# One-hot construction on VectorE: per-tile tensor_scalar calls replaced by two wide tensor_tensor calls, with the edge weights staged in PSUM

A Trainium2 kernel in Tile, reviewed for correctness before it was run.

## The reference

~~~python
import numpy as np
import jax
import jax.numpy as jnp
def _softmax(x, axis=-1):
    return jax.nn.softmax(x, axis=axis)
def _gelu(x):
    return jax.nn.gelu(x, approximate=True)
def _silu(x):
    return jax.nn.silu(x)
def _sigmoid(x):
    return jax.nn.sigmoid(x)
def _layernorm(x, axis=-1, eps=1e-05):
    m = jnp.mean(x, axis=axis, keepdims=True)
    v = jnp.var(x, axis=axis, keepdims=True)
    return (x - m) / jnp.sqrt(v + eps)
def _scatter_add(tgt, idx, src, axis=0):
    return tgt.at[idx].add(src)
def _segment_sum(src, seg, n):
    return jax.ops.segment_sum(src, seg, n)
kernel_name = 'mk_gnn_resnorm_d1_gnn_r8_859a8e'
def setup_inputs(seed: int=0):
    np.random.seed(seed)
    _w = jnp.asarray
    def _rec_inputs():
        import jax
        import jax.numpy as jnp
        _gk = jax.random.key(seed)
        x = -0.0003713 + 1 * jax.random.normal(jax.random.fold_in(_gk, 1), (12500, 128), jnp.float32)
        src = jax.random.randint(jax.random.fold_in(_gk, 2), (200000,), 0, 12500, jnp.int32)
        dst = jax.random.randint(jax.random.fold_in(_gk, 3), (200000,), 0, 12500, jnp.int32)
        _o = jnp.argsort(dst, stable=True)
        src = src[_o]
        dst = dst[_o]
        edge_type_8 = jax.random.randint(jax.random.fold_in(_gk, 12), (200000,), 0, 8, jnp.int32)
        return (x, src, dst, edge_type_8)
    x, src, dst, edge_type_8 = _rec_inputs()
    def _L0_gnn_setup():
        import jax, jax.numpy as jnp
        import numpy as np
        N_NODES = 12500
        N_EDGES = 200000
        HIDDEN = 128
        N_REL = 8
        N_BASES = 8
        N_LAYERS = 2
        def _rgcn_conv(x, src, dst, et, basis, comp, root, bias):
            W = jnp.einsum('rb,bio->rio', comp, basis)
            xw = jnp.einsum('ni,rio->nro', x, W)
            msgs = xw[src, et]
            seg = dst * N_REL + et
            summed = jax.ops.segment_sum(msgs, seg, num_segments=N_NODES * N_REL)
            cnt = jax.ops.segment_sum(jnp.ones((msgs.shape[0],), x.dtype), seg, num_segments=N_NODES * N_REL)
            mean = summed / jnp.maximum(cnt, 1.0)[:, None]
            agg = mean.reshape(N_NODES, N_REL, HIDDEN).sum(axis=1)
            return agg + x @ root + bias
        key = jax.random.key(seed)
        ks = jax.random.split(key, 8)
        x = jax.random.normal(ks[0], (N_NODES, HIDDEN), dtype=jnp.float32)
        edge_index = jax.random.randint(ks[1], (2, N_EDGES), 0, N_NODES, dtype=jnp.int64)
        edge_type = jax.random.randint(ks[2], (N_EDGES,), 0, N_REL, dtype=jnp.int64)
        s = 1.0 / np.sqrt(HIDDEN)
        basis = jax.random.normal(ks[3], (N_LAYERS, N_BASES, HIDDEN, HIDDEN), dtype=jnp.float32) * s
        comp = jax.random.normal(ks[4], (N_LAYERS, N_REL, N_BASES), dtype=jnp.float32) * (1.0 / np.sqrt(N_BASES))
        root = jax.random.normal(ks[5], (N_LAYERS, HIDDEN, HIDDEN), dtype=jnp.float32) * s
        bias = jnp.zeros((N_LAYERS, HIDDEN), dtype=jnp.float32)
        return {'x': x, 'edge_index': edge_index, 'edge_type': edge_type, 'basis': basis, 'comp': comp, 'root': root, 'bias': bias}
    _L0_gnn_all = _L0_gnn_setup()
    _L0_gnn_in = {k: v for k, v in _L0_gnn_all.items() if k in ('basis', 'comp', 'root', 'bias')}
    del _L0_gnn_all
    return {'x': x, 'src': src, 'dst': dst, 'edge_type_8': edge_type_8, 'L0_gnn_basis': _L0_gnn_in['basis'], 'L0_gnn_comp': _L0_gnn_in['comp'], 'L0_gnn_root': _L0_gnn_in['root'], 'L0_gnn_bias': _L0_gnn_in['bias']}
def reference(x, src, dst, edge_type_8, L0_gnn_basis, L0_gnn_comp, L0_gnn_root, L0_gnn_bias):
    import jax
    import jax.numpy as jnp
    def _L0_gnn_ref(x, edge_index, edge_type, basis, comp, root, bias):
        import jax, jax.numpy as jnp
        import numpy as np
        N_NODES = 12500
        N_EDGES = 200000
        HIDDEN = 128
        N_REL = 8
        N_BASES = 8
        N_LAYERS = 2
        def _rgcn_conv(x, src, dst, et, basis, comp, root, bias):
            W = jnp.einsum('rb,bio->rio', comp, basis)
            xw = jnp.einsum('ni,rio->nro', x, W)
            msgs = xw[src, et]
            seg = dst * N_REL + et
            summed = jax.ops.segment_sum(msgs, seg, num_segments=N_NODES * N_REL)
            cnt = jax.ops.segment_sum(jnp.ones((msgs.shape[0],), x.dtype), seg, num_segments=N_NODES * N_REL)
            mean = summed / jnp.maximum(cnt, 1.0)[:, None]
            agg = mean.reshape(N_NODES, N_REL, HIDDEN).sum(axis=1)
            return agg + x @ root + bias
        src, dst = (edge_index[0], edge_index[1])
        h = x
        for l in range(N_LAYERS):
            h_new = _rgcn_conv(h, src, dst, edge_type, basis[l], comp[l], root[l], bias[l])
            h_new = jax.nn.relu(h_new)
            h = h_new + h
        return h
    edge_index = jnp.stack([src, dst])
    x = _layernorm(x + _L0_gnn_ref(x, edge_index, edge_type_8, L0_gnn_basis, L0_gnn_comp, L0_gnn_root, L0_gnn_bias), axis=-1)
    return x
_drawn_inputs = setup_inputs
def setup_inputs(seed=0):
    import zlib
    import numpy as np
    out = dict(_drawn_inputs(seed))
    spreads = {'L0_gnn_bias': (0.0, 0.1)}
    factors = {}
    for name, (base, spread) in spreads.items():
        noise = np.random.default_rng([zlib.crc32(name.encode()), seed]).standard_normal(out[name].shape)
        drawn = base * np.exp(spread * noise) if base else spread * noise
        out[name] = jnp.asarray(drawn.astype(out[name].dtype))
    for name, factor in factors.items():
        out[name] = (out[name] * factor).astype(out[name].dtype)
    return out
~~~

## The kernel before

This version passed the check below.

Parts that the change does not touch are left out, as marked.

~~~python
from contextlib import ExitStack
import concourse.bass as bass
import concourse.tile as tile
from concourse import mybir
from concourse.masks import make_identity
from concourse._compat import with_exitstack
F32 = mybir.dt.float32
F16 = mybir.dt.float16
I32 = mybir.dt.int32
U8 = mybir.dt.uint8
BF16 = mybir.dt.bfloat16
AF = mybir.ActivationFunctionType
ALU = mybir.AluOpType
AX = mybir.AxisListType
PSUM = bass.MemoryType.PSUM
DRAM = bass.MemoryType.DRAM
P_MAX = 128
@with_exitstack
def general_path(
    ctx: ExitStack,
    tc: tile.TileContext,
    x: bass.AP,
# ... lines 23 to 30 left out
):
    nc = tc.nc
    P = 128
    N, D = x.shape
    E = src.shape[0]
    L, NB = basis.shape[0], basis.shape[1]
    R = comp.shape[1]
    NT = (N + P - 1) // P
    G = 4
    NACC = 2
    T = -(-E // (P * G)) * G
    NG = T // G
    FULL = E // T
    TAIL = E - FULL * T
    ROWS = NT * P * R
    SPARE = N * R + R
    assert SPARE + P <= ROWS and D == P and FULL == P - 1 and R * NT <= 1024
    const = ctx.enter_context(tc.tile_pool(name="g_const", bufs=1))
    dram = ctx.enter_context(tc.tile_pool(name="g_dram", bufs=1, space=DRAM))
    src_i = const.tile([P, T], I32, name="src_i")
    key_f = const.tile([P, T], F32, name="key_f")
    lo_h = const.tile([P, T], F16, name="lo_h")
    hk_f = const.tile([P, T], F32, name="hk_f")
    pad0 = 96
    with tc.tile_pool(name="g_edges", bufs=1) as ep:
        dst_i = ep.tile([P, T], I32, name="dst_i")
        et_i = ep.tile([P, T], I32, name="et_i")
# ... lines 58 to 62 left out
        ia = ep.tile([P, T], I32, name="ia")
        fa = ep.tile([P, T], F32, name="fa")
        etf = ep.tile([P, T], F32, name="etf")
# ... lines 66 to 70 left out
        ib = ep.tile([P, T], I32, name="ib")
        fb = ep.tile([P, T], F32, name="fb")
# ... lines 73 to 75 left out
    ident = const.tile([P, P], F32, name="ident")
    make_identity(nc, ident)
    jmp = const.tile([P, P], I32, name="jmp")
    nc.gpsimd.iota(jmp, pattern=[[1, P]], base=0, channel_multiplier=-1)
    earlier = const.tile([P, P], F32, name="earlier")
    nc.vector.tensor_scalar(earlier, jmp, 0.0, None, op0=ALU.is_lt)
    lo_io = const.tile([P, P], F16, name="lo_io")
    nc.gpsimd.iota(lo_io, pattern=[[1, P]], base=0, channel_multiplier=0,
                   allow_small_or_imprecise_dtypes=True)
    hk_io = const.tile([P, NT * R], F16, name="hk_io")
    nc.gpsimd.iota(hk_io, pattern=[[1, NT * R]], base=0, channel_multiplier=0,
                   allow_small_or_imprecise_dtypes=True)
    spare = const.tile([P, 1], F32, name="spare")
    nc.gpsimd.iota(spare, pattern=[[0, 1]], base=SPARE, channel_multiplier=1,
                   allow_small_or_imprecise_dtypes=True)
    eps = const.tile([P, 1], F32, name="eps")
    nc.vector.memset(eps, 1e-5)
    FREE = ROWS * D // P
    ZC = FREE // 14
    accs = [[dram.tile([ROWS, D], F32, name=f"acc{l}_{i}") for i in range(NACC)] for l in range(L)]
    h1_d = dram.tile([N, D], F32, name="h1_d")
# ... lines 97 to 101 left out
    w_sb = const.tile([P, L, R + 1, D], F32, name="w_sb")
    bias_sb = const.tile([P, L, D], F32, name="bias_sb")
    x_sb = const.tile([P, NT, D], F32, name="x_sb")
    h1_sb = const.tile([P, NT, D], F32, name="h1_sb")
    inv = const.tile([P, NT * R], F32, name="inv")
    idx = const.tile([P, T], I32, name="idx")
    def weights():
        with tc.tile_pool(name="g_wload", bufs=1) as wp:
            comp_sb = wp.tile([P, L * R * NB], F32, name="comp_sb")
# ... lines 111 to 114 left out
            for l in range(L):
                b_sb = wp.tile([P, NB, D], F32, name="b_sb")
# ... lines 117 to 126 left out
        NF = N // P
# ... lines 128 to 132 left out
    def edges(l, table, cnt):
        AHEAD = 3
        with ExitStack() as es:
            gp = es.enter_context(tc.tile_pool(name=f"g_gp{l}", bufs=AHEAD + 2))
            wk = es.enter_context(tc.tile_pool(name=f"g_wk{l}", bufs=2))
            pk_p = es.enter_context(tc.tile_pool(name=f"g_pk{l}", bufs=3, space=PSUM))
            pa_p = es.enter_context(tc.tile_pool(name=f"g_pa{l}", bufs=3, space=PSUM))
            rows = {}
            def gather(g):
                rows[g] = gp.tile([P, G, D], F32, name="rows")
# ... lines 143 to 149 left out
            for g in range(NG):
                ts = slice(g * G, (g + 1) * G)
                pk = pk_p.tile([P, G, P], F32, name="pk")
# ... lines 153 to 155 left out
                same = wk.tile([P, G, P], F32, name="same", bufs=3)
                nc.vector.tensor_tensor(same, pk, key_f[:, ts].unsqueeze(2).to_broadcast([P, G, P]),
                                        op=ALU.is_equal)
                if l == 0:
                    dup = wk.tile([P, G, P], F32, name="dup")
                    nc.vector.tensor_tensor(dup, same, earlier[:, None, :].to_broadcast([P, G, P]),
                                            op=ALU.mult)
                    n_dup = wk.tile([P, G], F32, name="n_dup")
                    nc.vector.tensor_reduce(n_dup, dup, axis=AX.X, op=ALU.max)
                    off = wk.tile([P, G], F32, name="off")
# ... lines 166 to 168 left out
                    lo1 = wk.tile([P, G, P], F16, name="lo1")
# ... lines 170 to 172 left out
                    hk1 = wk.tile([P, G, NT * R], F16, name="hk1")
# ... lines 174 to 183 left out
                pa = pa_p.tile([P, G, D], F32, name="pa")
                for j in range(G):
                    nc.tensor.matmul(pa[:, j, :], same[:, j, :], xg[:, j, :], start=True, stop=True)
                sums = gp.tile([P, G, D], F32, name="sums")
# ... lines 188 to 196 left out
    def nodes(l, h_sb):
        last = l == L - 1
        with ExitStack() as es:
            sp = es.enter_context(tc.tile_pool(name=f"g_sp{l}", bufs=2))
            wk = es.enter_context(tc.tile_pool(name=f"g_nw{l}", bufs=2))
            pt_p = es.enter_context(tc.tile_pool(name=f"g_pt{l}", bufs=2, space=PSUM))
            po_p = es.enter_context(tc.tile_pool(name=f"g_po{l}", bufs=2, space=PSUM))
            for nt in range(NT):
# ... lines 205 to 207 left out
                for i in range(NACC):
                    si = sp.tile([P, R * D], F32, name=f"s{i}")
# ... lines 210 to 212 left out
                diag = wk.tile([P, R, P], F32, name="diag")
# ... lines 214 to 216 left out
                mT = wk.tile([P, R + 1, P], F32, name="mT")
                for r0 in range(0, R + 1, 4):
                    r1 = min(r0 + 4, R + 1)
                    pt = pt_p.tile([P, 4, P], F32, name=f"pt{r0}", bufs=2)
# ... lines 221 to 228 left out
                po = po_p.tile([P, D], F32, name="po")
                for r in range(R + 1):
                    nc.tensor.matmul(po[:n], mT[:, r, :n], w_sb[:, l, r, :], start=(r == 0), stop=(r == R))
                y = wk.tile([P, D], F32, name="y")
                nc.vector.tensor_add(y[:n], po[:n], bias_sb[:n, l, :])
                h_new = wk.tile([P, D], F32, name="h_new") if last else h1_sb[:, nt, :]
# ... lines 235 to 239 left out
                v = wk.tile([P, D], F32, name="v")
                nc.vector.tensor_add(v[:n], h_new[:n], x_sb[:n, nt, :])
                st = wk.tile([P, nc.vector.BN_STATS_DIM], F32, name="st")
                nc.vector.bn_stats(st[:n], v[:n])
                mv = wk.tile([P, nc.vector.BN_AGGR_DIM], F32, name="mv")
                nc.vector.bn_aggr(mv[:n], st[:n])
                rs = wk.tile([P, 1], F32, name="rs")
                nc.scalar.activation(rs[:n], mv[:n, 1:2], AF.Sqrt, bias=eps[:n])
                nc.vector.reciprocal(rs[:n], rs[:n])
                o = wk.tile([P, D], F32, name="o")
                nc.vector.tensor_scalar(o[:n], v[:n], mv[:n, 0:1], rs[:n], op0=ALU.subtract, op1=ALU.mult)
                nc.scalar.dma_start(out[n0:n0 + n, :], o[:n])
    with tc.tile_pool(name="g_cntp", bufs=1, space=PSUM) as cp:
        cnt = cp.tile([P, 2, 512], F32, name="cnt")
        with tc.tile_pool(name="g_zp", bufs=1) as zp:
            zeros = zp.tile([P, ZC], F32, name="zeros")
# ... lines 256 to 267 left out
class Plan:
    def __init__(self, tc, lanes):
        nc = tc.nc
        self.engines = {"PE": nc.tensor, "ACT": nc.scalar, "DVE": nc.vector, "POOL": nc.gpsimd, "SP": nc.sync}
        self.sems = {e: tc.alloc_semaphore(f"s_{e}") for e in self.engines}
        self.lanes = {}
        for kind, n in lanes.items():
            for i in range(n):
                self.sems[kind, i] = tc.alloc_semaphore(f"s_{kind}{i}")
# ... lines 277 to 365 left out
class Ring:
    def __init__(self, pool, n, shape, dtype, name):
        self.name, self.at = name, 0
        self.tiles = n if pool is None else [pool.tile(shape, dtype, name=f"{name}{i}") for i in range(n)]
# ... lines 370 to 387 left out
):
    nc = tc.nc
    P = 128
    N, D = x.shape
    E = src.shape[0]
    L, NB = basis.shape[0], basis.shape[1]
    R = comp.shape[1]
    NT = (N + P - 1) // P
    K = P // R
    T = -(-E // P)
    LAST = E - (T - 1) * P
    B = -(-T // P)
    BF = T // P
    TL = T - BF * P
    Q = 8
    NQ = -(-T // Q)
    G = 8
    NG = -(-T // G)
    GB = P // G
    HALO = 48
    C = P + 2 * HALO
    W = P + HALO
    S4 = 4
    AHEAD = 5
    CLOSE = 2
    LATE = 6
    H = R // 2
    S = 8
    GN = P * S
    NX = -(-N // GN)
    HA = 24
    FIRST = 10
    TABLE = 50
    SOLO = 50
    FLAG = 100
    SOON = 16
    DONE = NT - 4
    FULL = NQ - 4
    CAP = 32
    NW = 76
    BU = P // CAP
    NGR = NT // 3
    SIZE = [3] * (NGR - NT % 3) + [4] * (NT % 3)
    FIRST_OF = [sum(SIZE[:g]) for g in range(NGR)]
    NTL = NGR // BU
    TU = 2
    NU = NTL // TU
    GU = TU * BU
    SEG = R * NW // 2
    EVERY = 3
    TURN = 4
    LATER = NT - 6
    FROM = 1
    ROUTED = list(range(FROM + 7 * EVERY // NU + 1, 192, EVERY))
    NR = len(ROUTED)
    SORT = 96
    RC, RL = 16, 32
    SINGLES = [("SP", 0, range(191, NQ * Q - 80, 56))]
    SINGLE = {(l, t): (i, k) for i, (_, l, ts) in enumerate(SINGLES) for k, t in enumerate(ts)}
    LISTED = (14, NQ - 24)
# ... lines 448 to 453 left out
    const = ctx.enter_context(tc.tile_pool(name="const", bufs=1))
    dram = ctx.enter_context(tc.tile_pool(name="dram", bufs=1, space=DRAM))
    psum = ctx.enter_context(tc.tile_pool(name="psum", bufs=1, space=PSUM))
    def keep(shape, dtype, name):
        return const.tile(shape, dtype, name=name)
    y_d = dram.tile([N * R, D], F32, name="y_d")
    w_d = dram.tile([L, R * D, D], F32, name="w_d")
    h_d = dram.tile([NT, D, P], F32, name="h_d")
# ... lines 462 to 519 left out
    NV = NR * Q
# ... lines 521 to 567 left out
    bank = psum.tile([P, 4 * P], I32, name="cols")
    cols = bank[:, :P].bitcast(F16)
    key_p = bank[:, P:P + 2 * W].bitcast(F16).rearrange("p (b c) -> p b c", b=4)
    s_b = [(psum.tile([P, 4, P], F32, name=f"s{i}"), ("ps", i)) for i in range(2)]
    y_full = (psum.tile([P, 4, P], F32, name="y"), ("py", 0))
    y_b = [(y_full[0][:, 0, :], y_full[1])]
    po_b = [(psum.tile([P, 4, P], F32, name=f"po{i}"), ("po", i)) for i in range(2)]
    pt_b = (psum.tile([P, 4, P], F32, name="pt"), ("pt", 0))
    ct_b = (psum.tile([P, 4, P], F32, name="ct"), ("ct", 0))
# ... lines 577 to 589 left out
    off_d = [dram.tile([len(ts), P], I32, name=f"off_d{i}") for i, (_, _, ts) in enumerate(SINGLES)]
# ... lines 591 to 608 left out
    def vcopy(out_t, in_t, reads, writes):
        vec(lambda: nc.vector.tensor_copy(out_t, in_t), reads, writes)
    def in_turn(emits):
        def emit():
            for e in emits:
# ... lines 614 to 659 left out
    def single(l, t):
# ... lines 661 to 664 left out
        return hw_b[e][k % 2], [("hw_" + e, k % 2, c) for c in range(P // RC)]
    def singles_in(l, i0, i1):
        return [single(l, i) for i in range(i0, i1) if (l, i) in SINGLE]
    def gather(l, q):
# ... lines 669 to 684 left out
        fixes = l == 1 and q == SOON // Q
        def some(i0, i1):
            def emit():
                ins = []
# ... lines 689 to 708 left out
        else:
            plan.add("POOL", some(i0, i0 + n), reads,
                     [cell + (0,), cell + (1,)] + (fix_rows_c if fixes else []), lane="gq",
                     n=n + fixes - len(singles_in(l, i0, i0 + n)), after=after)
    def gather_left(i):
        t, c = left_rows_b[i % len(left_rows_b)]
# ... lines 715 to 719 left out
    def gathers(l, o):
        if o + AHEAD < NQ - LATE:
            gather(l, o + AHEAD)
        elif NQ - LATE <= o + CLOSE < NQ:
            gather(l, o + CLOSE)
        return o + CLOSE == NQ - 1
    def mixers():
        for op, val, a, f in ((ALU.logical_shift_right, 4, "p_b", "p_bf"), (ALU.bitwise_and, K - 1, "p_r", "p_rf")):
            vec(lambda op=op, val=val, a=a: nc.vector.tensor_single_scalar(small[a], part, val, op=op), ["part"], [a])
            vec(lambda a=a, f=f: nc.vector.tensor_copy(small[f], small[a]), [a], [f])
        vec(lambda: nc.vector.tensor_scalar(pick[:, :NB], iota_f[:, :NB], small["p_bf"], None, op0=ALU.is_equal),
            ["iota", "p_bf"], ["pick0"])
        vec(lambda: nc.vector.tensor_scalar(pick[:, NB:NB + K], iota_f[:, :K], small["p_rf"], None, op0=ALU.is_equal),
            ["iota", "p_rf"], ["pick1"])
        c3 = comp_sb.rearrange("p (m b) -> p m b", b=NB)
        vec(lambda: nc.vector.tensor_tensor(c3, c3, pick[:, None, :NB].to_broadcast([P, L * R, NB]), op=ALU.mult),
            ["pick0"], ["comp"])
        vec(lambda: nc.vector.tensor_reduce(mix, c3, axis=AX.X, op=ALU.add), ["comp"], ["mix"])
        vec(lambda: nc.vector.tensor_tensor(mixer, mix.unsqueeze(2).to_broadcast([P, L * R, K]),
                                            pick[:, None, NB:NB + K].to_broadcast([P, L * R, K]), op=ALU.mult),
            ["mix", "pick1"], ["mixer"])
    def weights(l, banks):
# ... lines 742 to 754 left out
    def blocks(a, b0, b1, c0, c1):
        return bass.AP(tensor=a.tensor, offset=a.offset + b0 * P * P + c0,
                       ap=[[P, P], [P * P, b1 - b0], [1, c1 - c0]])
    groups = [(0, 1)] + [(b, min(b + 4, B)) for b in range(1, B, 4)]
    def load_ends(b0, b1):
        for q, a, t, nm in (("ACT", dst, dx, "dx"), ("SP", et, ex, "ex")):
            load(t[:, b0:min(b1, BF), :], blocks(a, b0, min(b1, BF), -HALO, P + HALO), [],
                 [(nm, b) for b in range(b0, min(b1, BF))], q)
            if b1 == B:
                load(t[:TL - 1, BF, :], rows(a, BF * P, TL - 1, -HALO, P + HALO), [("pad", nm)], [(nm, BF)], q)
# ... lines 765 to 768 left out
    def start():
# ... lines 770 to 782 left out
        vec(lambda: nc.vector.memset(ex[:, BF, :], R), [], [("pad", "ex")])
        vec(lambda: nc.vector.tensor_scalar(ident, jmp, 0.0, None, op0=ALU.is_equal), ["jmp"], ["ident"])
        for q, a, t, nm in (("ACT", dst, dx, "dx"), ("SP", et, ex, "ex")):
            load(t[0:1, 0, HALO:], rows(a, 0, 1, 0, P + HALO), [], [(nm, 0, 1)], q)
# ... lines 787 to 839 left out
    def counts(i, alone=False):
# ... lines 841 to 849 left out
        vec(lambda: nc.vector.tensor_single_scalar(low[:, :nb], dx[:, bs], 255, op=ALU.bitwise_and), dxc, ["low"])
        vec(in_turn([lambda b=b: nc.vector.scalar_tensor_tensor(key[:, b], low[:, b], float(R), ex[:, b0 + b],
                                                                op0=ALU.mult, op1=ALU.add) for b in range(nb)]),
            exc + ["low"], ["key"])
        vec(lambda: nc.vector.tensor_copy(bank[:, P:P + nb * W // 2].rearrange("p (b c) -> p b c", b=nb),
                                          key[:, :nb, :W].bitcast(I32)), ["key"], ["keyp"])
        yield
        for s0 in range(1, HALO, S4):
            ss = range(s0, min(s0 + S4, HALO))
            eq, ec = eqs.take()
            for s in ss:
                one = (lambda s=s, eq=eq, s0=s0: nc.vector.tensor_tensor(
                    eq[:, s - s0, :nb, HALO - s:HALO + P], key_p[:, :nb, HALO - s:HALO + P],
                    key[:, :nb, HALO:HALO + P + s], op=ALU.is_equal), ["key", "keyp"], [ec + (s - s0,)])
                if alone:
                    vec(*one)
# ... lines 866 to 885 left out
        copy(et_f[:, :nb], ex[:, bs, main], exc, [ef])
        turned_sum("ACT", kr, "kr", [(rel, [rc + (b,) for b in range(nb)], ident, "ident"),
                                     (et_f, [ef], id_k, "id_k")], b0, b1)
        yield
# ... lines 890 to 912 left out
    def where():
        dxc = ends("dx", 0, B) + [("dx", 0, n) for n in (1, 2, 3)] + [("pad", "dx")]
        vec(lambda: nc.vector.tensor_copy(first, dx[:, :, HALO]), dxc, ["first"])
        for op, val, a, f in ((ALU.bitwise_and, G - 1, "p_in", "p_inf"), (ALU.logical_shift_right, 3, "p_g", "p_gf")):
            vec(lambda op=op, val=val, a=a: nc.vector.tensor_single_scalar(small[a], part, val, op=op), ["part"], [a])
            vec(lambda a=a, f=f: nc.vector.tensor_copy(small[f], small[a]), [a], [f])
        vec(lambda: nc.vector.tensor_scalar(sel, iota_f[:, :G].unsqueeze(2).to_broadcast([P, G, K]), small["p_inf"],
                                            None, op0=ALU.is_equal), ["iota", "p_inf"], ["sel"])
        vec(lambda: nc.vector.tensor_scalar(mine, iota_f[:, :GB], small["p_gf"], None, op0=ALU.is_equal),
            ["iota", "p_gf"], ["mine"])
        vec(lambda: nc.vector.tensor_tensor(spread, first.unsqueeze(2).to_broadcast([P, B, GB]),
                                            mine[:, None, :].to_broadcast([P, B, GB]), op=ALU.mult),
            ["first", "mine"], ["spread"])
        pt, pc = pt_b
# ... lines 927 to 934 left out
        vec(lambda: nc.vector.tensor_scalar(base[:, :, :, 1], base[:, :, :, 1], 64.0, None, op0=ALU.add), bc, ["base"])
        vec(lambda: nc.vector.tensor_tensor(pos.rearrange("p b g -> p (b g)"), pf,
                                            base.rearrange("p b a c -> p (b a c)"), op=ALU.subtract),
            [pc, "base"] + bc, ["pos"])
        vec(lambda: nc.vector.tensor_scalar(pos, pos, small["p_rf"], None, op0=ALU.add), ["p_rf"], ["pos"])
    def check_edges(b):
        dxc = [("dx", b), ("dx", b, 1), ("dx", b, 2), ("dx", b, 3), ("pad", "dx")]
# ... lines 942 to 956 left out
    def check_span():
        dxc = ends("dx", 0, B) + [("dx", 0, n) for n in (1, 2, 3)] + [("pad", "dx")]
        checked.append(True)
        for emit, r, wr in (
# ... lines 961 to 971 left out
            (lambda: nc.vector.tensor_scalar(lsp[:, 0:1], lsp[:, 0:1], float(K - 1), None, op0=ALU.is_gt), [], "lsp0"),
            (lambda: nc.vector.tensor_scalar(lsp[:, 1:2], part_f, float(TL - 1), None, op0=ALU.is_equal),
             ["part_f"], "lsp1"),
            (lambda: nc.vector.tensor_tensor(fails[:, B + 1:B + 2], lsp[:, 0:1], lsp[:, 1:2], op=ALU.mult),
# ... lines 976 to 978 left out
    def check_place():
        for emit, r, wr in (
            (lambda: nc.vector.tensor_scalar(real[:, BF:B], part_f, float(TL), None, op0=ALU.is_lt),
             ["part_f"], "real"),
            (lambda: nc.vector.tensor_tensor(spread, base.rearrange("p b a c -> p b (a c)"),
                                             mine[:, None, :].to_broadcast([P, B, GB]), op=ALU.mult),
             ["base", "mine"], "spread"),
            (lambda: nc.vector.tensor_reduce(off, spread, axis=AX.X, op=ALU.add), ["spread"], "off"),
# ... lines 987 to 995 left out
    def fix_list():
# ... lines 997 to 1008 left out
        vec(lambda: nc.vector.memset(every, 1.0), [], [ca])
        vec(lambda: nc.vector.tensor_scalar(after_me, cols[:, :P], part_f, -1.0, op0=ALU.is_lt, op1=ALU.mult),
            ["cols", "part_f"], [ca])
        def count():
            for j in range(SOON):
# ... lines 1014 to 1016 left out
        yield vec(lambda: nc.vector.tensor_tensor(slot, pt[:, 0, :SOON], f, op=ALU.mult), [pc], [ca])
        vec(lambda: nc.vector.tensor_reduce(tot[:, 0:1], slot, axis=AX.X, op=ALU.max), [], [ca])
        vec(lambda: nc.vector.tensor_scalar(fails[:, B + 3:B + 4], tot[:, 0:1], float(P), None, op0=ALU.is_gt),
            [ca], [("fails", B + 3)])
        yield vec(lambda: nc.vector.tensor_scalar(slot, slot, -1.0, None, op0=ALU.add), [], [ca])
        for half in range(2):
            hots = []
            for part4 in range(2):
                tb, cb = turns.take()
                hots.append((tb, cb))
                t0 = half * Q + part4 * 4
                yield vec(in_turn([lambda i=i, tb=tb, t0=t0: nc.vector.tensor_scalar(
                    tb[:, i, :], cols[:, :P], slot[:, t0 + i:t0 + i + 1], None, op0=ALU.is_equal) for i in range(4)]),
                    ["cols", ca], [cb])
            def collect(half=half, hots=hots):
                for i in range(Q):
                    last = nc.tensor.matmul(pt[:, 0, :3], hots[i // 4][0][:, i % 4, :], vals[:, half * Q + i, :],
                                            start=(i == 0), stop=(i == Q - 1))
                return last
            pe(collect, [ca] + [cb for _, cb in hots], [pc])
            if half == 0:
                turns.take()
                yield vec(lambda: nc.vector.tensor_copy(fix, pt[:, 0, :3]), [pc], ["fix"])
            else:
                yield vec(lambda: nc.vector.tensor_add(fix, pt[:, 0, :3], fix), [pc], ["fix"])
        vec(lambda: nc.vector.tensor_copy(fix_i, fix[:, 0:1]), ["fix"], ["fix_i"])
        vec(lambda: nc.vector.tensor_scalar(keepers, f, -1.0, 1.0, op0=ALU.mult, op1=ALU.add), [], [ca])
        yield vec(lambda: nc.vector.tensor_tensor(prod, vals[:, :, 0], keepers, op=ALU.mult), [], [ca])
        vec(lambda: nc.vector.tensor_copy(idy[:, :SOON], prod), [ca], [("idy", 0)])
        yield vec(lambda: nc.vector.tensor_tensor(w[:, :SOON], vals[:, :, 2], keepers, op=ALU.mult), [ca], [("wt", 0)])
    def check_all():
        pt, pc = pt_b
        pb = pt.rearrange("p b t -> p (b t)")
        pe(lambda: nc.tensor.matmul(pb[0:1, :B + 6], ones, fails, start=True, stop=True),
           ["ones"] + [("fails", b) for b in range(B + 6)], [pc])
        vec(lambda: nc.vector.tensor_reduce(nb_f, pb[0:1, :B + 6], axis=AX.X, op=ALU.max), [pc], ["nb_f"])
        vec(lambda: nc.vector.tensor_copy(bad, nb_f), ["nb_f"], ["bad"])
    def rows_of(j):
        return min(P, N - j * P)
    def tiles_of(g):
        return min(G, T - g * G)
    def in_quad(q):
        return min(Q, T - q * Q)
    dms, sT, ys, pl, ym = {}, {}, {}, {}, {}
    acc, carry, vs, xs, xT, wide = {}, {}, {}, {}, {}, {}
    def slot_hots(q):
        t, c = dms2[q] = dm2_r.take()
        o, oc = pl[q] = pl2_r.take()
        i0 = q * Q
        vec(in_turn([lambda i=i: nc.vector.tensor_scalar(
            t[:, i, :], cols[:, :2 * K], kr[:, i0 + i:i0 + i + 1], w[:, i0 + i:i0 + i + 1], op0=ALU.is_equal,
            op1=ALU.mult) for i in range(Q)]
            + [lambda: nc.vector.tensor_scalar(o, cols, pos[:, q // (2 * R), q % (2 * R):q % (2 * R) + 1], None,
                                               op0=ALU.is_equal)]),
            ["cols", "rel", ("wt", q * Q // P), "pos"], new(c) + new(oc))
        plan.mark("DVE")
    def onehot(l, q, g=None):
        if l == 1 and q < FULL and q not in ROUTED:
            slot_hots(q)
            if q != SOON // Q:
                return
            vec(lambda: nc.vector.tensor_scalar(fix_dm, cols[:, :2 * P], fix[:, 1:2], fix[:, 2:3], op0=ALU.is_equal,
                                                op1=ALU.mult), ["cols", "fix"], fix_dm_c)
            plan.mark("DVE")
            return
        if q >= NQ and (g is None or g < 0):
            return
        if l == 1 and q in ROUTED:
            i = ROUTED.index(q)
            o, c = pl[q] = pl2_r.take()
            vec(lambda: nc.vector.tensor_scalar(o[:NW], cols[:NW], pos2[:NW, i:i + 1], None,
                                                op0=ALU.is_equal), ["cols", "pos2"], new(c))
            d, dc = left_dm_b[i % 2]
            vec(lambda: nc.vector.tensor_scalar(d, cols, left[:, i, 1:2], wl[:, i:i + 1], op0=ALU.is_equal,
                                                op1=ALU.mult), ["cols", left_b[1] + (i,), wl_b[1]], new(dc))
            plan.mark("DVE")
            return
        emits, reads, cells = [], ["cols"], []
        if q < NQ:
            if l == 0:
                t = dm_t[:, q % 4 // 2, :].rearrange("p (b t c) -> p b t c", b=2, t=Q)[:, q % 2]
                cells += [("dm", q % 4)]
            else:
                t = dm_t[:, q % 2, :].rearrange("p (t c) -> p t c", t=Q)
                cells += [("dm", 2 * (q % 2)), ("dm", 2 * (q % 2) + 1)] + dm_home_c
            dms[l, q] = (t, list(cells))
            wide, ids = (P, kr) if l == 0 else (2 * P, near)
            for i in range(q * Q, q * Q + in_quad(q)):
                emits.append(lambda i=i: nc.vector.tensor_scalar(
                    t[:, i - q * Q, :wide], cols[:, :wide], ids[:, i:i + 1], w[:, i:i + 1], op0=ALU.is_equal,
                    op1=ALU.mult))
            b = q * Q // P
            reads += [("kr" if l == 0 else "near", b), ("wt", b)]
        if g is not None and g >= 0:
            m = tiles_of(g) * K
            o, c = pl[g] = pl_r.take()
            emits.append(lambda: nc.vector.tensor_scalar(
                o[:m], cols[:m], pos[:m, g // (2 * R), g % (2 * R):g % (2 * R) + 1], None, op0=ALU.is_equal))
            reads.append("pos")
            cells.append(c)
        for i, (e, r, c) in enumerate(between):
            emits.insert(2 * i + 1, e)
            reads += r
            cells += c
        between.clear()
        vec(in_turn(emits), reads, cells)
        plan.mark("DVE")
    def shape_of(n):
        m = min(GN, N - n * GN)
        return (P, S) if m == GN else (m // 2, 2)
    def in_rows(a, n):
        p, k = shape_of(n)
        return a[n * GN:n * GN + p * k, :].rearrange("(p s) d -> p (s d)", s=k)
    ends_at = [(j, rows_of(j)) for j in range((NX - 1) * S, NT)]
    assert len(ends_at) == 2
    def load_x(n):
        if n >= NX:
            return
        p, k = shape_of(n)
        t, c = xs[n] = xg_r.take()
        if n == NX - 1:
            for s, (j, p) in enumerate(ends_at):
                load(t[:p, s, :], x[j * P:j * P + p, :], [], [c])
            return
        load(t[:p, :k, :].rearrange("p s d -> p (s d)"), in_rows(x, n), [], [c])
    def by_slot(t, n):
        p, k = shape_of(n)
        return t[:, :p * k].rearrange("f (p s) -> f s p", s=k)
    def turn_x(n, h):
        p, k = shape_of(n)
        pt, pc = pt_b
        m = min(4, k)
        def first_step():
            t, c = xs[n]
            if h == 0:
                xT[n] = wide_r.take()
# ... lines 1153 to 1172 left out
    def means(o, half=None):
        t, c = rows_g[0, o]
        d, dc = dms[0, o]
        n = in_quad(o)
        def some(i0, i1):
            def emit():
                for i in range(i0, i1):
                    one = single(0, o * Q + i)
                    last = nc.tensor.matmul(s_b[i // 4][0][:, i % 4, :], t[:, i, :] if one is None else one[0],
# ... lines 1182 to 1190 left out
    def take_means(o, half=None):
        n = in_quad(o)
        if o not in sT:
            sT[o] = sT_r.take()
        t, c = sT[o]
        for h in range(-(-n // 4)) if half is None else (half,):
            m = min(4, n - 4 * h)
            s, sc = s_b[h]
            copy(t[:, :, 4 * h:4 * h + m, :].rearrange("p r t k -> p t r k"),
# ... lines 1200 to 1239 left out
    def finish(l, k, apart=False):
        n = rows_of(k)
        def first_step():
            a, ac = acc[k] if apart and k + 1 < NT else acc.pop(k)
            emits, reads, cells = [], [ac, ("bias_t", l)], []
            if k >= 0:
                vs[k] = a, ac
            if (l, k) == (1, NT - 1):
                return
            if k >= 0:
                t, c = carry.pop(k)
                emits.append(lambda: nc.vector.tensor_add(a[:, :n], a[:, :n], t[:, :n]))
                reads.append(c)
            if k + 1 < NT and not apart:
                nt, ncell = carry[k + 1] = carry_r.take()
                emits.append(lambda: nc.vector.tensor_scalar(nt, a[:, P:], bias_t[:, l:l + 1], None, op0=ALU.add))
                cells.append(ncell)
            vec(in_turn(emits), reads, cells)
        def second_step():
            if k < 0:
# ... lines 1260 to 1265 left out
            else:
                ht, hc = hb.pop(k)
                res, rc = ht[:, :n], [hc]
                g = k * P // GN
                if g not in wide:
                    wide[g] = wide_r.take()
                o, oc = wide[g][0][:, k * P % GN:k * P % GN + n], [wide[g][1] + (k,)]
            vec(lambda: nc.vector.scalar_tensor_tensor(o, v[:, :n], 0.0, res, op0=ALU.max, op1=ALU.add),
                [vc] + rc, oc)
# ... lines 1275 to 1317 left out
    nodes = nodes_b[0].bitcast(F16)[:, :4]
    segs_p, nodes_p = bank[:, P:P + SEG].bitcast(F16), bank[:, P + SEG:P + SEG + 2].bitcast(F16)
    ta, tb = (b[0].rearrange("p (n k) -> p n k", k=Q) for b in (ta_b, tb_b))
    ti = ta_b[0].bitcast(I32).rearrange("p (n k) -> p n k", k=Q)
# ... lines 1322 to 1324 left out
    lo_d = dram.tile([NR, NGR, CAP], F16, name="lo_d")
    sc_d = dram.tile([NR, 2, NGR * CAP], F32, name="sc_d")
# ... lines 1327 to 1329 left out
    def values():
        blocks_r = range(ROUTED[0] * Q // P, B)
        ids = [("idy", b) for b in blocks_r]
        nears = [("near", b) for b in blocks_r]
        wts = [("wt", b) for b in blocks_r]
# ... lines 1335 to 1340 left out
        yield
        vec(in_turn([lambda j=j: nc.vector.tensor_scalar(nodes[:, j:j + 1], part_f, float(j * P + 1), None, op0=ALU.add)
                     for j in range(4)]), ["part_f"], [nodes_b[1]])
        yield
        a, i1, i2 = of_routed(idy), ti, tb
        vec(lambda: nc.vector.tensor_single_scalar(i1, a, 10, op=ALU.logical_shift_right), ids, [ta_b[1]])
        vec(lambda: nc.vector.tensor_copy(tb, i1), [ta_b[1]], [tb_b[1]])
        yield vec(lambda: nc.vector.tensor_copy(val[:, :, :, 4], i1), [ta_b[1]], [val_b[1]])
# ... lines 1349 to 1355 left out
        yield vec(lambda: nc.vector.tensor_copy(grp, i1), [ta_b[1]], [grp_b[1]])
        wide = [g for g in range(1, NGR) if FIRST_OF[g] > 3 * g]
        assert wide == [NGR - 1] and FIRST_OF[NGR - 1] == 3 * NGR - 2
        vec(lambda: nc.vector.tensor_scalar(tb, grp, float(NGR - 1), float(-P), op0=ALU.is_ge, op1=ALU.mult),
            [grp_b[1]], [tb_b[1]])
        vec(lambda: nc.vector.scalar_tensor_tensor(tb, grp, float(-3 * P), tb, op0=ALU.mult, op1=ALU.add),
            [grp_b[1]], [tb_b[1]])
        vec(lambda: nc.vector.tensor_single_scalar(i1, a, 3, op=ALU.logical_shift_right), ids, [ta_b[1]])
        yield vec(lambda: nc.vector.scalar_tensor_tensor(val[:, :, :, 0], i1, 1.0, tb, op0=ALU.add, op1=ALU.add),
                  [ta_b[1], tb_b[1]], [val_b[1]])
        vec(lambda: nc.vector.tensor_single_scalar(i1, a, 8 * P - 1, op=ALU.bitwise_and), ids, [ta_b[1]])
        vec(lambda: nc.vector.tensor_copy(val[:, :, :, 5], i1), [ta_b[1]], [val_b[1]])
        yield vec(lambda: nc.vector.tensor_copy(val[:, :, :, 3], of_routed(near)), nears, [val_b[1]])
        vec(lambda: nc.vector.tensor_single_scalar(i1, a, R - 1, op=ALU.bitwise_and), ids, [ta_b[1]])
        yield vec(lambda: nc.vector.tensor_scalar(i2, i1, float(NW), None, op0=ALU.mult), [ta_b[1]], [tb_b[1]])
        near_r = of_routed(near)
        f0 = pt[:, 0, :NR]
        pe(lambda: nc.tensor.matmul(f0, zero_at, near_r[:, :, 0], start=True, stop=True), [zero_b[1]] + nears, [pc])
        vec(lambda: nc.vector.tensor_tensor(ta, near_r, f0.unsqueeze(2).to_broadcast([P, NR, Q]), op=ALU.subtract),
            nears + [pc], [ta_b[1]])
        yield vec(lambda: nc.vector.tensor_scalar(pos2[:NW], pt[:NW, 0, :NR], part_f[:NW], None, op0=ALU.add),
# ... lines 1377 to 1399 left out
    def groups_of(x):
# ... lines 1401 to 1403 left out
        vec(lambda: nc.vector.tensor_tensor(
            o3[:, 1:], cols[:, None, :NGR].to_broadcast([P, Q, NGR]),
            grp[:, x].unsqueeze(2).to_broadcast([P, Q, NGR]), op=ALU.is_equal), ["cols", grp_b[1]], [oc])
        vec(lambda: nc.vector.tensor_tensor(r1[:, 2:], o3[:, 1:], o3[:, :Q], op=ALU.add), [oc], [run1_b[1]])
        vec(lambda: nc.vector.tensor_tensor(r2, r1[:, 2:], r1[:, :Q], op=ALU.add), [run1_b[1]], [rc])
# ... lines 1409 to 1412 left out
    def earlier_of(x):
        b, bc = ct_b
        reads, emits = [tri_b[1], one_b[1]], []
        def sums(at_b, one, two):
            nc.tensor.matmul(at_b, tri, one, start=True, stop=False)
            nc.tensor.matmul(at_b[:, 1:], every, two[:, :Q - 1], start=False, stop=False)
            return nc.tensor.matmul(at_b[:, 5:], every, two[:, :Q - 5], start=False, stop=True)
        if x < NR:
            (o3, oc), (r2, rc) = hots_of(x), run2(x)
            reads += [oc, rc]
            emits.append(lambda: sums(counts_in(b), o3[:, 1:], r2))
        if x > 0:
            f0, _, f2, _, fc = flags(x - 1)
            reads.append(fc)
            emits.append(lambda: sums(before_in(b), f0, f2))
        pe(in_turn(emits), reads, [bc])
    def ranks_of(x):
        (o3, oc), (vv, vc), (jt, jc), (ct, cc) = hots_of(x), v_b[x % 2], j_b, count_b
# ... lines 1431 to 1442 left out
        vec(lambda: nc.vector.tensor_tensor(
            j3, cols[:, None, :CAP].to_broadcast([P, Q, CAP]), rk.unsqueeze(2).to_broadcast([P, Q, CAP]),
            op=ALU.is_equal), ["cols", rc], [jc])
        vec(lambda: nc.vector.tensor_tensor(
            v4, j3[:, :, None, :].to_broadcast([P, Q, 3, CAP]),
            val[:, x, :, :3].unsqueeze(3).to_broadcast([P, Q, 3, CAP]), op=ALU.mult), [jc, val_b[1]], [vc])
    def lefts_of(x):
        f0, _, _, _, fc = flags(x)
# ... lines 1451 to 1456 left out
        vec(lambda: nc.vector.tensor_tensor(
            h3, cols[:, None, 1:P + 1].to_broadcast([P, Q, P]), lv.unsqueeze(2).to_broadcast([P, Q, P]),
            op=ALU.is_equal), ["cols", lc], [hc])
    def slots_of(x):
# ... lines 1461 to 1505 left out
    HC = 3 * GU * CAP + sum(n > 3 for n in SIZE) * CAP
# ... lines 1507 to 1555 left out
    misc = po_b[1]
    def turn_rows(j0, b, bc):
        j1 = min(j0 + TURN, NT)
        def first_step():
# ... lines 1560 to 1781 left out
    def add_rows(q, k, opens, last, between_last=None):
# ... lines 1783 to 1788 left out
        if root_in:
            ht, hc = hb[k][0][:, :rows_of(k)], hb[k][1]
            more += [hc, ("w", 1, R)]
        def some(i0, i1):
            def emit():
                for i in range(i0, i1):
# ... lines 1795 to 1828 left out
    def last_norm(i):
# ... lines 1830 to 1835 left out
        A, M = nc.vector.BN_STATS_DIM, nc.vector.BN_AGGR_DIM
# ... lines 1837 to 1852 left out
    def norm(n):
# ... lines 1854 to 1857 left out
        A, M = nc.vector.BN_STATS_DIM, nc.vector.BN_AGGR_DIM
# ... lines 1859 to 2222 left out
):
    nc = tc.nc
    flag = ctx.enter_context(tc.tile_pool(name="flag", bufs=1))
    bad = flag.tile([1, 1], I32, name="bad")
# ... lines 2227 to 2238 left out
_INS = ["x", "src", "dst", "edge_type_8", "L0_gnn_basis", "L0_gnn_comp", "L0_gnn_root", "L0_gnn_bias"]
_OUTS = [((12500, 128), "float32")]
def kernel(**inputs):
# ... lines 2242 to 2248 left out
    for name in _INS:
        a = _np.ascontiguousarray(inputs[name])
        arrays[f"in_{name}_dram"] = a
        args.append(nc.dram_tensor(f"in_{name}_dram", a.shape, _mybir.dt.from_np(a.dtype), kind="ExternalInput").ap())
    for i, (shape, dtype) in enumerate(_OUTS):
        dt = _mybir.dt.from_np(_np.dtype(dtype))
        args.append(nc.dram_tensor(f"out_{i}_dram", shape, dt, kind="ExternalOutput").ap())
# ... lines 2256 to 2261 left out
~~~

## The change

The weighted one-hots that feed the gather matmuls are built with eight small `tensor_scalar` instructions per quad of tiles. The change builds a whole quad with one broadcast `is_equal` and one broadcast multiply, for `slot_hots` in layer 1 and for most quads of layer 0. The weights are copied 64 tiles at a time into a spare part of the `cols` PSUM bank. Each `tensor_tensor` then has only one SBUF input and leaves the port that GpSimd needs for its descriptors alone.

~~~diff
--- before.py
+++ after.py
@@ -1058,16 +1058,28 @@
     def in_quad(q):
         return min(Q, T - q * Q)
     dms, sT, ys, pl, ym = {}, {}, {}, {}, {}
     acc, carry, vs, xs, xT, wide = {}, {}, {}, {}, {}, {}
+    w_p = bank[:, P + SEG + 2:P + SEG + 2 + 8 * Q].bitcast(F32)
+    in_bank = [None]
+    def in_psum(l, q):
+        b = q // 8
+        n = min(T, 8 * Q * (b + 1)) - 8 * Q * b
+        if in_bank[0] == (l, b):
+            return []
+        in_bank[0] = l, b
+        return [lambda: nc.vector.tensor_copy(w_p[:, :n], w[:, 8 * Q * b:8 * Q * b + n])]
+    def hots(t, ids, q, n, m):
+        i0, j0 = q * Q, q % 8 * Q
+        return [lambda: nc.vector.tensor_tensor(t, cols[:, None, :m].to_broadcast([P, n, m]),
+                                                ids[:, i0:i0 + n].unsqueeze(2).to_broadcast([P, n, m]),
+                                                op=ALU.is_equal),
+                lambda: nc.vector.tensor_tensor(t, t, w_p[:, j0:j0 + n].unsqueeze(2).to_broadcast([P, n, m]),
+                                                op=ALU.mult)]
     def slot_hots(q):
         t, c = dms2[q] = dm2_r.take()
         o, oc = pl[q] = pl2_r.take()
-        i0 = q * Q
-        vec(in_turn([lambda i=i: nc.vector.tensor_scalar(
-            t[:, i, :], cols[:, :2 * K], kr[:, i0 + i:i0 + i + 1], w[:, i0 + i:i0 + i + 1], op0=ALU.is_equal,
-            op1=ALU.mult) for i in range(Q)]
-            + [lambda: nc.vector.tensor_scalar(o, cols, pos[:, q // (2 * R), q % (2 * R):q % (2 * R) + 1], None,
+        vec(in_turn(in_psum(1, q) + hots(t, kr, q, Q, 2 * K) + [lambda: nc.vector.tensor_scalar(o, cols, pos[:, q // (2 * R), q % (2 * R):q % (2 * R) + 1], None,
                                                op0=ALU.is_equal)]),
             ["cols", "rel", ("wt", q * Q // P), "pos"], new(c) + new(oc))
         plan.mark("DVE")
     def onehot(l, q, g=None):
@@ -1100,12 +1112,16 @@
                 t = dm_t[:, q % 2, :].rearrange("p (t c) -> p t c", t=Q)
                 cells += [("dm", 2 * (q % 2)), ("dm", 2 * (q % 2) + 1)] + dm_home_c
             dms[l, q] = (t, list(cells))
             wide, ids = (P, kr) if l == 0 else (2 * P, near)
-            for i in range(q * Q, q * Q + in_quad(q)):
-                emits.append(lambda i=i: nc.vector.tensor_scalar(
-                    t[:, i - q * Q, :wide], cols[:, :wide], ids[:, i:i + 1], w[:, i:i + 1], op0=ALU.is_equal,
-                    op1=ALU.mult))
+            if l == 0 and 4 <= q < NQ - 2:
+                n = in_quad(q)
+                emits += in_psum(l, q) + hots(t[:, :n, :wide], ids, q, n, wide)
+            else:
+                for i in range(q * Q, q * Q + in_quad(q)):
+                    emits.append(lambda i=i: nc.vector.tensor_scalar(
+                        t[:, i - q * Q, :wide], cols[:, :wide], ids[:, i:i + 1], w[:, i:i + 1], op0=ALU.is_equal,
+                        op1=ALU.mult))
             b = q * Q // P
             reads += [("kr" if l == 0 else "near", b), ("wt", b)]
         if g is not None and g >= 0:
             m = tiles_of(g) * K
~~~

## The check

The check is the build for the chip, then a run in the instruction-level simulator with its race detector on. The run must end, and the outputs must be finite and agree with the reference within bounds. The ways it can end:

A. it passes
B. a data race: two accesses to the same memory (SBUF, PSUM or DRAM) that nothing orders, a PSUM bank conflict among them
C. a semaphore race: a wait that different increments can meet, or an increment or clear that is not ordered with a wait and can change what the wait sees
D. deadlock or hang: instructions wait on each other for ever, whether the build finds the cycle, the simulator stops, or the run times out
E. NaN or inf turns up in an output or on the way
F. wrong values: finite, but they differ from the reference by more than the check allows
G. a read of memory that was never written or still holds another tile's data, or an access out of bounds
H. the build refuses the kernel: no space, an operand or instruction that the hardware rules do not allow, or a check of the builder such as low-precision accumulation
I. the chip stops the program with an error

## The review, before the run

**Order inside one plan step (least trusted).** `hots` returns two lambdas. The first writes `t` with `is_equal`; the second is `nc.vector.tensor_tensor(t, t, w_p[...], op=ALU.mult)`, which reads what the first wrote. `in_psum` puts a copy into `w_p` ahead of them, and the multiply reads that too. All of them go into a single `vec(in_turn(...), reads, cells)`. The plan sees one step with one set of cells, so it can place waits only in front of the step.

The visible start of `in_turn` is a loop over `emits`; its remaining lines are left out, and nothing shown suggests a wait per item. The other visible uses pack independent instructions: the old one-hots wrote disjoint `t[:, i, :]`, and `finish` touches `a[:, :n]` and `a[:, P:]`. Dependent VectorE instructions elsewhere are separate `vec` calls joined by a cell, such as `comp`→`mix`→`mixer`, or the chain on `ca`. The Trainium skill's page "VectorE: DVE Perf Modes" says that the drain between two VectorE instructions does not make a same-engine read-after-write safe and that a semaphore is needed. The first such pair is at layer 0, q=4. A race detector that follows this rule reports it there.

**Cells of `w_p`.** No cell names it. The copy at the next group of eight quads overwrites bytes that the previous step's multiply read. No cell of its own orders that copy after the multiply.

**Layout of the bank.** SEG = 8·76/2 = 304, so `w_p` is I32 columns 434 to 498 of 512. It clears `segs_p` (128–432) and `nodes_p` (432–434). `key_p` is `bank[:, P:P + 2 * W]` with W = 176, which is 128–480. Columns 434–480 are therefore shared: `w_p` entries 0–45 and elements 84–175 of `key_p`'s fourth block.

T = 1563 and B = 13, so the count groups are (0,1), (1,5), (5,9) and (9,13), and every later group has nb = 4. Their comparisons are fed through `between` into layer 0's `onehot`, twelve batches per group. They cannot all be finished before q=4.

- A weight copy at q = 4, 8, 16, … can destroy live keys, so duplicates are missed and the mean weights are wrong.
- A key copy can leave F16 key pairs to be read as F32 weights. Keys of 512 and up read as 2^65 or more, whose square overflows F32 in the variance.

Since neither side names the other's cell, the plan cannot separate them. Even if same-engine order counts as ordered, this leads to wrong values or inf.

**Cache key.** `in_bank` holds `(l, b)` with 64 tiles per b. That is half of a 128-tile `("wt", block)`, so the existing read cell covers the whole copy. The layer is part of the key, so the fix to `w[:, :SOON]` is copied again for layer 1. Safe.

**Shapes and tails.** NQ = 196. For layer 0, q < 194 always has eight tiles. In `in_psum`, `min(T, ...)` bounds the last copy. `t[:, :n, :wide]` and `ids[:, i0:i0 + n]` agree. Safe.

**Operands.** Each `tensor_tensor` has one PSUM input (`cols` or `w_p`) and one SBUF input. The Trainium skill's page "PSUM — Partial Sum Buffer" allows at most one. The `w_p` write is F32, so the 4-byte write rule holds. Safe.

**Other engines.** The visible accesses to this bank are VectorE's, so a bank collision is not apparent. PE's wait on the one-hots rests on the last instruction of the step, as before.

**Numerics.** 0/1 times w rounds as the fused form did. Safe.

**`between` insertion.** With fewer `emits`, later inserts land at the end of the list. Their order is kept.

**Space, deadlock, semaphores.** There is no new tile, step or increment. Unchanged.

Chances: A 7%, B 54%, C 1%, D 2%, E 12%, F 20%, G 2%, H 2%, I 0%.

Forecast: B

## The result

The version failed with a data race.

~~~text
RaceCondition: Single-core race (core 0)
READ(cols_135) without proper synchronization with prior op WRITE(cols_135) which is DVE instruction #157, but this READ is only synchronized with DVE instructions through #156.
Prior Instruction I-884 : DVE TensorCopy wait:S[s_PE]>=28 out=[dt.float32@cols_135_set+434:[[512, 128], [1, 64]]] in=[dt.float32@w_73_set:[[1664, 128], [1, 64]]] 
Current Instruction I-885 : DVE TensorTensor out=[dt.float16@arena_85_set+6183:[[38144, 128], [224, 4], [1, 137]]] in=[dt.float16@cols_135_set+295:[[1024, 128], [176, 4], [1, 137]], dt.float16@arena_85_set+15152:[[38144, 128], [224, 4], [1, 137]]] op=AluOpType.is_equal 
~~~

## The repair

A later version passed the same check. Against the failing version:

~~~diff
--- before.py
+++ after.py
@@ -1053,40 +1053,42 @@
         vec(lambda: nc.vector.tensor_copy(bad, nb_f), ["nb_f"], ["bad"])
     def rows_of(j):
         return min(P, N - j * P)
     def tiles_of(g):
         return min(G, T - g * G)
     def in_quad(q):
         return min(Q, T - q * Q)
     dms, sT, ys, pl, ym = {}, {}, {}, {}, {}
     acc, carry, vs, xs, xT, wide = {}, {}, {}, {}, {}, {}
-    w_p = bank[:, P + SEG + 2:P + SEG + 2 + 8 * Q].bitcast(F32)
+    w_p = bank[:, P + 2 * W:P + 2 * W + 4 * Q].bitcast(F32)
     in_bank = [None]
     def in_psum(l, q):
-        b = q // 8
-        n = min(T, 8 * Q * (b + 1)) - 8 * Q * b
+        b = q // 4
+        n = min(T, 4 * Q * (b + 1)) - 4 * Q * b
         if in_bank[0] == (l, b):
             return []
         in_bank[0] = l, b
-        return [lambda: nc.vector.tensor_copy(w_p[:, :n], w[:, 8 * Q * b:8 * Q * b + n])]
+        return [lambda: nc.vector.tensor_copy(w_p[:, :n], w[:, 4 * Q * b:4 * Q * b + n])]
     def hots(t, ids, q, n, m):
-        i0, j0 = q * Q, q % 8 * Q
-        return [lambda: nc.vector.tensor_tensor(t, cols[:, None, :m].to_broadcast([P, n, m]),
+        i0, j0 = q * Q, q % 4 * Q
+        return (lambda: nc.vector.tensor_tensor(t, cols[:, None, :m].to_broadcast([P, n, m]),
                                                 ids[:, i0:i0 + n].unsqueeze(2).to_broadcast([P, n, m]),
                                                 op=ALU.is_equal),
                 lambda: nc.vector.tensor_tensor(t, t, w_p[:, j0:j0 + n].unsqueeze(2).to_broadcast([P, n, m]),
-                                                op=ALU.mult)]
+                                                op=ALU.mult))
     def slot_hots(q):
         t, c = dms2[q] = dm2_r.take()
         o, oc = pl[q] = pl2_r.take()
-        vec(in_turn(in_psum(1, q) + hots(t, kr, q, Q, 2 * K) + [lambda: nc.vector.tensor_scalar(o, cols, pos[:, q // (2 * R), q % (2 * R):q % (2 * R) + 1], None,
+        same, scaled = hots(t, kr, q, Q, 2 * K)
+        vec(in_turn([same] + in_psum(1, q) + [lambda: nc.vector.tensor_scalar(o, cols, pos[:, q // (2 * R), q % (2 * R):q % (2 * R) + 1], None,
                                                op0=ALU.is_equal)]),
-            ["cols", "rel", ("wt", q * Q // P), "pos"], new(c) + new(oc))
+            ["cols", "rel", ("wt", q * Q // P), "pos"], new(c) + new(oc) + ["w_p"])
+        vec(scaled, ["w_p"], c if isinstance(c, list) else [c])
         plan.mark("DVE")
     def onehot(l, q, g=None):
         if l == 1 and q < FULL and q not in ROUTED:
             slot_hots(q)
             if q != SOON // Q:
                 return
             vec(lambda: nc.vector.tensor_scalar(fix_dm, cols[:, :2 * P], fix[:, 1:2], fix[:, 2:3], op0=ALU.is_equal,
                                                 op1=ALU.mult), ["cols", "fix"], fix_dm_c)
             plan.mark("DVE")
@@ -1109,39 +1111,43 @@
                 t = dm_t[:, q % 4 // 2, :].rearrange("p (b t c) -> p b t c", b=2, t=Q)[:, q % 2]
                 cells += [("dm", q % 4)]
             else:
                 t = dm_t[:, q % 2, :].rearrange("p (t c) -> p t c", t=Q)
                 cells += [("dm", 2 * (q % 2)), ("dm", 2 * (q % 2) + 1)] + dm_home_c
             dms[l, q] = (t, list(cells))
             wide, ids = (P, kr) if l == 0 else (2 * P, near)
             if l == 0 and 4 <= q < NQ - 2:
                 n = in_quad(q)
-                emits += in_psum(l, q) + hots(t[:, :n, :wide], ids, q, n, wide)
+                same, scaled = hots(t[:, :n, :wide], ids, q, n, wide)
+                emits += [same] + in_psum(l, q)
             else:
                 for i in range(q * Q, q * Q + in_quad(q)):
                     emits.append(lambda i=i: nc.vector.tensor_scalar(
                         t[:, i - q * Q, :wide], cols[:, :wide], ids[:, i:i + 1], w[:, i:i + 1], op0=ALU.is_equal,
                         op1=ALU.mult))
             b = q * Q // P
             reads += [("kr" if l == 0 else "near", b), ("wt", b)]
         if g is not None and g >= 0:
             m = tiles_of(g) * K
             o, c = pl[g] = pl_r.take()
             emits.append(lambda: nc.vector.tensor_scalar(
                 o[:m], cols[:m], pos[:m, g // (2 * R), g % (2 * R):g % (2 * R) + 1], None, op0=ALU.is_equal))
             reads.append("pos")
             cells.append(c)
+        then = [] if q >= NQ or l or not 4 <= q < NQ - 2 else [(scaled, dms[l, q][1])]
         for i, (e, r, c) in enumerate(between):
             emits.insert(2 * i + 1, e)
             reads += r
             cells += c
         between.clear()
-        vec(in_turn(emits), reads, cells)
+        vec(in_turn(emits), reads, cells + (["w_p"] if then else []))
+        for e, c in then:
+            vec(e, ["w_p"] + c, c)
         plan.mark("DVE")
     def shape_of(n):
         m = min(GN, N - n * GN)
         return (P, S) if m == GN else (m // 2, 2)
     def in_rows(a, n):
         p, k = shape_of(n)
         return a[n * GN:n * GN + p * k, :].rearrange("(p s) d -> p (s d)", s=k)
     ends_at = [(j, rows_of(j)) for j in range((NX - 1) * S, NT)]
     assert len(ends_at) == 2
~~~

## Which parts matter

Each of these was run through the same check:

- only the part of the repair at lines 1062 to 1066 (from `w_p = bank[:, P + SEG + 2:P + SEG + 2 + 8 * Q].bitcast(F32)`) of the failing version: was refused by the build ("IndexError: slice (Some(32), Some(40), None) for dimension 1 is out of range [0, 32] for [128, 32] /   line 2248, in kernel_body: plan.emit() /   line 356, in emit: ins = emit()")
- only the part of the repair at lines 1081 to 1083 (from `vec(in_turn(in_psum(1, q) + hots(t, kr, q, Q, 2 * K) + [lambda: nc.vec`) of the failing version: failed with a data race, as before
- only the part of the repair at lines 1118 to 1118 (from `emits += in_psum(l, q) + hots(t[:, :n, :wide], ids, q, n, wide)`) of the failing version: failed with a data race ("RaceCondition: Single-core race (core 0) / WRITE(cols_135) without proper synchronization with prior op READ(cols_135) which is DVE instruction #158, but this WRITE is only synchronized with DVE instructions through #156. / Prior Instruction I-885 : DVE TensorTensor out=[dt.float16@arena_85_set+6183:[[38144, 128], [224, 4], [1, 137]]] in=[dt.float16@cols_135_set+295:[[1024, 128], [176, 4], [1, 137]], dt.float16@arena_85_set+15152:[[38144, 128], [224, 4], [1, 137]]] op=AluOpType.is_equal ")
- the repair without its part at lines 1062 to 1066 (from `w_p = bank[:, P + SEG + 2:P + SEG + 2 + 8 * Q].bitcast(F32)`) of the failing version: failed with a data race ("RaceCondition: Single-core race (core 0) / WRITE(cols_135) without proper synchronization with prior op READ(cols_135) which is DVE instruction #158, but this WRITE is only synchronized with DVE instructions through #156. / Prior Instruction I-885 : DVE TensorTensor out=[dt.float16@arena_85_set+6183:[[38144, 128], [224, 4], [1, 137]]] in=[dt.float16@cols_135_set+295:[[1024, 128], [176, 4], [1, 137]], dt.float16@arena_85_set+15152:[[38144, 128], [224, 4], [1, 137]]] op=AluOpType.is_equal ")
- the repair without its part at lines 1133 to 1138 (from `for i, (e, r, c) in enumerate(between):`) of the failing version: gave wrong values ("output 0 (12500, 128): relative error 5.347e-01 (under 2e-2 is asked for); farthest at (9151, 50): 4.364046096801758 for 0.3553010821342468")

## Why

**The fault.** The new weight buffer lies on top of live keys in the same PSUM bank, and the writer and a reader share one plan step.

The failing version places the weights with `w_p = bank[:, P + SEG + 2:P + SEG + 2 + 8 * Q].bitcast(F32)`. With SEG = 304 that is 4-byte columns 434–498 of 512. The keys are `bank[:, P:P + 2 * W]` with W = 176, columns 128–480. Columns 434–480 belong to both.

**How the message arises.**
- I-884 writes 64 F32 values at `cols_135_set+434` from the start of `w`. That is the copy for group b = 0.
- I-885 reads F16 from `cols_135_set+295` in four blocks of 137, step 176. The keys start at F16 element 256, so 295 is `HALO - s` = 39. Hence s = 9, and P + s = 137. It is a counting comparison, the first of the batch s0 = 9, with nb = 4.
- Its fourth block covers F16 elements 823–960. The copy covers 868–996. They share 92 elements.

The two are adjacent because of `emits.insert(2 * i + 1, e)`. The list begins [copy, `is_equal`, multiply], so the first entry of `between` goes to index 1, straight after the copy. Only layer 0 combines a group-0 copy with `between`, so the step is the first of q = 4..7, which is q = 4 if quads are taken in order. Copy and comparison sit in one `vec(in_turn(emits), reads, cells)`, with no wait between them. The comparison is therefore synchronized only through DVE #156, while the copy is #157. The detector does not count VectorE program order as ordering.

**What removes it.** `w_p = bank[:, P + 2 * W:P + 2 * W + 4 * Q].bitcast(F32)` moves the weights to columns 480–512, which no shown view of the bank uses. Only 32 words fit there, so the chunk, `b`, `n`, the copy's source and `j0` go from eight quads to four. These belong together: the part at lines 1062 to 1066 alone was refused with slice 32..40 out of 32, because `q % 8 * Q` is 32 at q = 4.

The runs settle that this repair needs the move. Without that part the race stays, turned round: `[same] + in_psum(l, q)` puts the copy after the comparison, so the copy's WRITE is unordered with I-885's READ. The reorder at line 1118 alone gives the same message. The `slot_hots` part alone leaves the first race as it was.

The other half of the repair takes the multiply out into its own `vec`, joined by the cell `"w_p"`. That orders copy before multiply, `is_equal` before multiply, and the next copy after the last multiply. The run without lines 1133 to 1138 gave wrong values, most likely because `scaled` is then never emitted in layer 0 and its one-hots stay unweighted. It ended without a race report, although by the code the copy and the inserted comparisons still share one step there, no longer on the same bytes. It does not test the multiply, which layer 0 then lacks.

This cures the fault: the bytes no longer overlap, and the true dependences get waits.

**Not settled.** No run moves `w_p` consistently and keeps `is_equal` and multiply in one step. By the rule in the message, that pair should be reported too (not run). Nor did any run with the overlap reach the value comparison.

## On a chip

It would do harm on a chip: by the code, 46 of the 64 copied weights overwrite 92 elements of a key block that comparisons from s = 9 on still read, so the duplicate counts go wrong even with strict VectorE order. Besides, the Trainium skill's page "VectorE: DVE Perf Modes" says that a VectorE instruction may read stale what the one before it wrote when no semaphore stands between, which touches the unsplit `is_equal` and multiply where no inserted instruction stands between them. No chip run is shown.

## The review in hindsight

The review chose the right letter and found both ingredients. The deciding step was that "The plan sees one step with one set of cells, so it can place waits only in front of the step", together with the sum that columns 434–480 are shared with `key_p`.

Its flaw is the pair it expected first. It named `is_equal` and multiply on `t`, and treated the overlap mainly as a route to wrong values or inf. The tool reported the overlap itself as the race, at the copy and an inserted comparison.

The step that went by too quickly was "With fewer `emits`, later inserts land at the end of the list. Their order is kept." That holds for later inserts, but the first goes to index 1. Writing the list out as [copy, comparison, `is_equal`, ...] would have put the write of columns 434–498 directly before a read of columns up to 480, inside one step.

## What to carry to other kernels

When a change takes a spare part of a shared PSUM bank, list every view of that bank with its start and end in one unit, and compare those that are live together. When instructions are packed into one scheduled step, write out the final list, inserted items included, and look for any pair that touches the same bytes, at least one of the two writing. VectorE program order does not count as ordering, so the two instructions of a truly dependent pair need a wait or an explicit drain between them (in this kernel, separate steps joined by a named cell), while buffers that are live together need disjoint bytes, since ordering alone would still let one destroy the other. Swapping the pair only turns a read-after-write race into a write-after-read one.
